# A change to a kernel

A Trainium2 kernel in raw Bass. Each change is traced through the code before it is run; then its result is given, and at the end why.

## The inputs

From the reference program:

~~~python
kernel_name = 'mk_decoder_postln_d1_seqx_r8_6a964c'
~~~

The reference program's inputs, by name, type and shape:

~~~text
x: float32 [4, 256, 256]
fside_BxS2xS2_0: float32 [4, 256, 256]
ctx_1024: float32 [4, 256, 128]
L0_attn_Lambda_unconstrained_re: float32 [32]
L0_attn_Lambda_im: float32 [32]
L0_attn_B_re: float32 [32, 256]
L0_attn_B_im: float32 [32, 256]
L0_attn_C_re: float32 [256, 32]
L0_attn_C_im: float32 [256, 32]
L0_attn_D: float32 [256]
L0_attn_log_Delta: float32 [64]
L0_ffn_gate_up_proj: float32 [8, 352, 256]
L0_ffn_down_proj: float32 [8, 256, 176]
L0_ffn_router_w: float32 [8, 256]
~~~

## The kernel

This version passes the check below. Parts that the changes do not touch are left out, as marked.

~~~python
from contextlib import ExitStack
import math
import concourse.bass as bass
from concourse import mybir
F32 = mybir.dt.float32
F32R = mybir.dt.float32r
BF16 = mybir.dt.bfloat16
I32 = mybir.dt.int32
U32 = mybir.dt.uint32
ALU = mybir.AluOpType
ACT = mybir.ActivationFunctionType
AX = mybir.AxisListType
P = 128
B = 4
S = 256
D = 256
TT = S // P
DC = D // P
# ... lines 19 to 21 left out
E = 8
H = 176
GU = 2 * H
# ... lines 25 to 27 left out
GUQ = GUW // 4
# ... lines 29 to 35 stand in the diff
NEG_BIAS = 0.01
# ... lines 37 to 44 left out
def decoder_block(nc, x, xT, wT, dwT, bT, c1, c2, params, d_rows, guT, dpT, out):
    with ExitStack() as ctx:
        def sb(name, shape, dt=F32):
            return ctx.enter_context(nc.sbuf_tensor(name, shape, dt))
        def sem(name):
            return ctx.enter_context(nc.semaphore(name))
        ps_gu = ctx.enter_context(nc.psum_tensor("ps_gu", [P, BANKS, 512], F32))
        ps_a = ctx.enter_context(nc.psum_tensor("ps_a", [P, 512], F32))
        ps_s = ctx.enter_context(nc.psum_tensor("ps_s", [P, 512], F32))
# ... lines 54 to 61 stand in the diff
        c1_raw, c2_raw = sb("c1_raw", [P, D]), sb("c2_raw", [P, D])
        cw1, cw2 = sb("cw1", [P, D]), sb("cw2", [P, D])
        d_raw, d_plus1 = sb("d_raw", [P, D]), sb("d_plus1", [P, D])
# ... lines 65 to 69 left out
        ident, ones = sb("ident", [P, P]), sb("ones", [P, P])
# ... lines 71 to 75 left out
        signs = sb("signs", [P, 3])
# ... lines 77 to 90 stand in the diff
        xs, ws = sb("xs", [P, DC, S]), sb("ws", [P, DC, 2 * I2])
        qmax, qsc, qinv = sb("qmax", [P, 4]), sb("qsc", [P, 4]), sb("qinv", [P, 4])
# ... lines 93 to 109 stand in the diff
        gap, half_tanh = sb("gap", [P, TT]), sb("half_tanh", [P, TT])
        one_hot = sb("one_hot", [P, 2, TT, E])
        both, apart = sb("both", [P, TT, E]), sb("apart", [P, TT, E])
        combine = sb("combine", [P, TT, E])
# ... lines 114 to 123 stand in the diff
            sem(n) for n in ("delta_ready", "ln_ready", "decay_log_ready", "decay_ready", "cycles_ready",
                             "trig_ready", "table_ready"))
        dve_chain, act_chain, pool_chain = sem("dve_chain"), sem("act_chain"), sem("pool_chain")
        guh_ready = sem("guh_ready")
        (p_done, z_ready, zc_ready, zs_ready, y_done, ures_ready, var1_ready, rstd1_ready, x1_ready, x1T_done,
         w_max_done, ratio_ready, smooth_ready, xs_ready, ws_ready, xsT_done, wsT_done, qsx_ready, qsw_ready,
         xqr_ready, wqr_ready, xqT_done, wqT_done, xq_ready, wq_ready, h_done, rows_done, rows_ready,
# ... lines 131 to 165 stand in the diff
                sp.dma_start(w_feat[:], wT[b].rearrange("(c p) o -> p c o", p=P)).then_inc(l_w, 16)
            def load_down(b):
                if b > 0:
                    sp.wait_ge(as2_ready, b)
                sp.dma_start(dw_feat[:], dwT[b]).then_inc(l_dw, 16)
            def store(b, t):
                sp.wait_ge(y3_ready, b * TT + t + 1)
                sp.dma_start(out[b, t * P:(t + 1) * P], y3[:, t]).then_inc(stored[t], 16)
            sp.dma_start(par[:], params).then_inc(l_par, 16)
            load_tokens(0)
            sp.dma_start(c1_raw[:], c1).then_inc(l_c, 16)
            sp.dma_start(c2_raw[:], c2).then_inc(l_c, 16)
# ... lines 178 to 190 stand in the diff
                    load_gate_up(b + 2)
# ... lines 192 to 196 left out
            for t in range(TT):
                sp.wait_ge(stored[t], 16 * (B + 1))
        @block.tensor
        def _(pe):
# ... lines 201 to 204 left out
            def gate_up(b, k):
                t, e = divmod(k, E)
                if k == 0:
                    pe.wait_ge(x2hi_ready, b + 1)
                    pe.wait_ge(x2lo_ready, b + 1)
# ... lines 210 to 217 stand in the diff
                for c in range(DC):
                    tok, col = slice(t * P, (t + 1) * P), slice(lo + e * GU, E + (e + 1) * GU)
                    last = split_matmul(ps_gu[:, k % BANKS, lo:E + GU], x2_hi[:, c, tok], x2_lo[:, c, tok],
# ... lines 221 to 227 left out
            def hid_transpose(b, t, g):
# ... lines 229 to 243 stand in the diff
                    pe.wait_ge(moe_read, b * TT + t)
                for c in range(lo, hi):
                    last = split_matmul(ps_out[:, 0:D], hid_hi[:, c], hid_lo[:, c], dp_hi[:, c], dp_lo[:, c],
# ... lines 247 to 249 left out
            def transpose_to(dst, src, done):
                for i, block_ in enumerate(src):
                    last = pe.transpose(dst[:, i * P:(i + 1) * P], block_, ident[:])
                last.then_inc(done, 1)
            def blocks(a, rows, cols):
                return [a[:, r, c * P:(c + 1) * P] for c in range(cols) for r in range(rows)]
            def row_broadcast(dst, columns, done):
                for i in range(2):
# ... lines 258 to 278 stand in the diff
                pe.wait_ge(ws_ready, b + 1)
                transpose_to(ps_a, blocks(ws, DC, 2), wsT_done)
            def quant_transpose(b):
                pe.wait_ge(xqr_ready, b + 1)
                transpose_to(ps_b, blocks(xq_r, TT, DC), xqT_done)
                pe.wait_ge(wqr_ready, b + 1)
                transpose_to(ps_a, blocks(wq_r, 2, DC), wqT_done)
            def expert_in(b):
# ... lines 287 to 294 left out
            def smooth2_transpose(b):
                pe.wait_ge(as2_ready, b + 1)
                transpose_to(ps_a, [as2[:, t * P:(t + 1) * P] for t in range(TT)], as2T_done)
                transpose_to(ps_b, [dws2[:, c * P:(c + 1) * P] for c in range(DC)], dws2T_done)
            def quant2_transpose(b):
                pe.wait_ge(aqr_ready, b + 1)
                transpose_to(ps_a, [aq_r[:, t] for t in range(TT)], aqT_done)
                pe.wait_ge(dqr_ready, b + 1)
                transpose_to(ps_b, [dq_r[:, c] for c in range(DC)], dqT_done)
            def expert_out(b):
                pe.wait_ge(aq_ready, b + 1)
                pe.wait_ge(dq_ready, b + 1)
                for t in range(TT):
                    last = pe.matmul(ps_a[:, t * D:(t + 1) * D], aq[:, t * P:(t + 1) * P], dq[:],
                                     start=True, stop=True)
                last.then_inc(out2_done, 1)
                row_broadcast(ps_b, qsc2[:, 2:4], rows2_done)
            def x2_transpose(b):
                pe.wait_ge(x2_ready, b + 1)
                transpose_to(ps_b, blocks(x2, TT, DC), x2T_done)
            def keep_busy(n):
                for _ in range(n):
                    pe.matmul(ps_gu[:, BANKS - 1, 0:P], ones[:], ones[:], start=True, stop=True)
            def body(m, b, s):
# ... lines 319 to 342 stand in the diff
                    if b is not None and k == 9:
                        quant2_transpose(b)
                    if m is not None and k == 10:
                        down(m, 0, 2)
                    if b is not None and k == 10:
                        expert_out(b)
                    if s is not None and k == 11:
# ... lines 350 to 361 stand in the diff
                if b is not None:
                    gate_up(b, 0)
# ... lines 364 to 368 left out
                if b is not None:
                    gate_up(b, 1)
                if m is not None:
                    down(m, 1, 2)
# ... lines 373 to 386 stand in the diff
            body(B - 1, None, None)
        @block.scalar
        def _(act):
            steps = [0]
            def then(ins):
                steps[0] += 1
                ins.then_inc(act_chain, 1)
                act.wait_ge(act_chain, steps[0])
            def silu(b, k):
                act.wait_ge(gu_done, b * SLOTS + k + 1)
                act.activation(sil[:, k % BANKS], ps_gu[:, k % BANKS, E:E + H], ACT.Silu).then_inc(sil_ready, 1)
            def hid_hi_copy(b, t, g):
                lo, hi = GROUPS[g]
# ... lines 400 to 405 stand in the diff
                    last = act.activation(xs[:, c], ps_s[:, c * S:(c + 1) * S], ACT.Copy,
# ... lines 407 to 413 left out
            def quant_x(b):
                act.wait_ge(qsx_ready, b + 1)
                for t in range(TT):
                    last = act.activation(xq_r[:, t], ps_b[:, t * D:(t + 1) * D], ACT.Identity,
                                          scale=qinv[:, t:t + 1], bias=round_bias[:])
                last.then_inc(xqr_ready, 1)
# ... lines 420 to 425 left out
            def unround_x(b):
                act.wait_ge(xqT_done, b + 1)
                act.activation(xq[:], ps_b[:].rearrange("p (c s) -> p c s", c=DC), ACT.Identity,
                               bias=unround_bias[:]).then_inc(xq_ready, 1)
# ... lines 430 to 433 left out
            def rows_copy(b):
                act.wait_ge(rows_done, b + 1)
# ... lines 436 to 442 stand in the diff
                    last = act.activation(aq_r[:, t], ps_a[:, t * I2:(t + 1) * I2], ACT.Identity,
                                          scale=qinv2[:, t:t + 1], bias=round_bias[:])
                last.then_inc(aqr_ready, 1)
            def unround2(b):
                act.wait_ge(aqT_done, b + 1)
                act.activation(aq[:], ps_a[:, 0:S], ACT.Identity, bias=unround_bias[:]).then_inc(aq_ready, 1)
                act.wait_ge(dqT_done, b + 1)
# ... lines 450 to 456 stand in the diff
                    act.wait_ge(gu_done, b * SLOTS)
                act.activation(x2_hi[:], ps_b[:].rearrange("p (c s) -> p c s", c=DC),
                               ACT.Copy).then_inc(x2hi_ready, 1)
# ... lines 460 to 464 left out
            def gap_tanh(b):
                act.wait_ge(gap_ready, b + 1)
                act.activation(half_tanh[:], gap[:], ACT.Tanh, scale=0.5).then_inc(tanh_ready, 1)
            def body(m, b, s):
# ... lines 469 to 516 left out
            act.activation(sv[:, 2:3], sv[:, 1:2], ACT.Ln, bias=1.0).then_inc(ln_ready, 1)
            act.wait_ge(cycles_ready, 1)
            act.activation(sin_t[:], cyc[:, 4], ACT.Sin, scale=TWO_PI)
# ... lines 520 to 536 stand in the diff
            x2_hi_copy(0)
# ... lines 538 to 549 left out
        def _(pool):
            steps = [0]
            def then(ins):
                steps[0] += 1
                ins.then_inc(pool_chain, 1)
                pool.wait_ge(pool_chain, steps[0])
            def restart():
# ... lines 557 to 571 stand in the diff
                pool.tensor_tensor(rs[:, 1], rs[:, 0], minus_half[:], ALU.pow).then_inc(ready, 1)
            def smoothing(b):
                pool.wait_ge(ratio_ready, b + 1)
                pool.tensor_tensor(smooth[:, 1], ratio[:], half_pair[:, 1], ALU.pow).then_inc(inverse_ready, 1)
                pool.tensor_tensor(smooth[:, 0], ratio[:], half_pair[:, 0], ALU.pow).then_inc(smooth_ready, 1)
            def smoothing2(b):
# ... lines 578 to 589 stand in the diff
                    pool.wait_ge(moe_read, TT * b)
                pool.tensor_tensor(x2_res[:], x2[:], ones[:, 0:1].broadcast_to([P, TT, D]),
                                   ALU.mult).then_inc(x2res_ready, 1)
            def rstd_out(b, t):
                pool.wait_ge(var3_ready, b * TT + t + 1)
                column = [rs3[:, t, i:i + 1] for i in range(4)]
                pool.tensor_tensor(column[2], mv3[:, t, 0:1], minus_one[:], ALU.mult)
                then(pool.tensor_tensor(column[0], mv3[:, t, 1:2], ln_eps[:, 0:1], ALU.add))
# ... lines 598 to 619 stand in the diff
                    keep_x2(b)
# ... lines 621 to 644 left out
            pool.tensor_tensor(sv[:, 3:4], euler[:], par[:, 2:3], ALU.pow).then_inc(delta_ready, 1)
            pool.wait_ge(decay_log_ready, 1)
            pool.tensor_tensor(sv[:, 7:8], euler[:], sv[:, 6:7], ALU.pow).then_inc(decay_ready, 1)
            pool.wait_ge(l_d, 16)
            then(pool.tensor_scalar(d_plus1[:], d_raw[:], 1.0, 1.0, ALU.mult, ALU.add))
            pool.wait_ge(l_c, 32)
            pool.tensor_scalar(cw1[:], c1_raw[:], signs[:, 0:1], 1.0, ALU.mult, ALU.mult)
# ... lines 652 to 658 stand in the diff
                pool.wait_ge(guh_ready, q + 1)
# ... lines 660 to 677 stand in the diff
            restart()
            with pool.Fori(1, B - 1) as b:
                body(b - 1, b, b + 1)
# ... lines 681 to 684 left out
        def _(dve):
            steps = [0]
            def then(ins):
                steps[0] += 1
                ins.then_inc(dve_chain, 1)
                dve.wait_ge(dve_chain, steps[0])
# ... lines 691 to 693 left out
            def hidden(b, k):
                t, e = divmod(k, E)
                dve.wait_ge(sil_ready, b * SLOTS + k + 1)
                group = {0: 0, 2: 1, 5: 2}.get(e)
                if group is not None and t > 0:
                    dve.wait_ge(hidT_done, b * TT * NG + (t - 1) * NG + group + 1)
                dve.scalar_tensor_tensor(hid[:, e * H:(e + 1) * H], sil[:, k % BANKS], combine[:, t, e:e + 1],
                                         ps_gu[:, k % BANKS, E + H:E + GU], ALU.mult, ALU.mult).then_inc(hid_ready, 1)
            def hid_lo_sub(b, t, g):
# ... lines 703 to 709 stand in the diff
                ins = dve.tensor_tensor(s3[:, t], ps_out[:, 0:D], x2_res[:, t], ALU.add)
# ... lines 711 to 719 left out
            def weight_max(b):
                dve.wait_ge(l_w, 16 * (b + 1))
                then(dve.tensor_reduce(amax_w[:, 0:DC], w_feat[:], AX.X, ALU.max, apply_absolute_value=True))
                then(dve.tensor_scalar(amax_w[:, 0:DC], amax_w[:, 0:DC], Q_EPS, None, ALU.max))
                dve.reciprocal(rec_w[:, 0:DC], amax_w[:, 0:DC])
            def weight_max2(b):
                dve.wait_ge(l_dw, 16 * (b + 1))
                then(dve.tensor_reduce(amax_w[:, DC:DC + 1], dw_feat[:], AX.X, ALU.max, apply_absolute_value=True))
                then(dve.tensor_scalar(amax_w[:, DC:DC + 1], amax_w[:, DC:DC + 1], Q_EPS, None, ALU.max))
# ... lines 729 to 741 stand in the diff
                then(last)
                for t in range(TT):
                    last = dve.bn_aggr(mv[:, t], st[:, t])
                last.then_inc(ready, 1)
# ... lines 746 to 763 stand in the diff
                then(dve.tensor_reduce(amax_x[:], ps_s[:].rearrange("p (c s) -> p c s", c=DC), AX.X, ALU.max,
# ... lines 765 to 775 left out
            def gate_up_scale(b):
                dve.wait_ge(h_done, b + 1)
                dve.wait_ge(rows_ready, b + 1)
                dve.scalar_tensor_tensor(gate[:], ps_b[:, 0:S], qsc[:, 2:3], scale_rows[:], ALU.mult,
                                         ALU.mult).then_inc(gate_ready, 1)
                then(dve.scalar_tensor_tensor(up[:], ps_b[:, S:2 * S], qsc[:, 3:4], scale_rows[:], ALU.mult,
# ... lines 782 to 788 stand in the diff
            def smooth2_both(b):
                dve.wait_ge(inverse2_ready, b + 1)
                dve.tensor_scalar(as2[:], act2[:], smooth2[:, 1:2], None, ALU.mult)
                dve.wait_ge(smooth2_ready, b + 1)
                dve.tensor_scalar(dws2[:], dw_feat[:], smooth2[:, 0:1], None, ALU.mult).then_inc(as2_ready, 1)
            def quant_scales2(b):
# ... lines 795 to 801 left out
                dve.reciprocal(qinv2[:], qsc2[:]).then_inc(qsc2_ready, 1)
                dve.wait_ge(qsc2_ready, b + 1)
                for c in range(DC):
                    last = dve.tensor_scalar(dq_r[:, c], ps_b[:, c * I2:(c + 1) * I2], qinv2[:, 2 + c:3 + c],
                                             ROUND, ALU.mult, ALU.add)
                last.then_inc(dqr_ready, 1)
            def expert_sum(b):
# ... lines 809 to 819 stand in the diff
            def x2_norm(b):
# ... lines 821 to 827 left out
            def x2_lo_sub(b):
                dve.wait_ge(x2hi_ready, b + 1)
                dve.tensor_tensor(x2_lo[:], ps_b[:].rearrange("p (c s) -> p c s", c=DC), x2_hi[:],
                                  ALU.subtract).then_inc(x2lo_ready, 1)
            def route_top(b):
                dve.wait_ge(gu_done, b * SLOTS + 1)
# ... lines 834 to 838 left out
                dve.tensor_tensor(gap[:], top[:, :, 0], top[:, :, 1], ALU.subtract).then_inc(gap_ready, 1)
# ... lines 840 to 850 left out
            def route_shares(b):
                dve.wait_ge(tanh_ready, b + 1)
# ... lines 853 to 856 left out
            def body(m, b, s):
# ... lines 858 to 892 stand in the diff
                        smooth_ratio(s)
# ... lines 894 to 918 left out
            def column(i):
                return sv[:, i:i + 1]
            def tables():
# ... lines 922 to 932 left out
                dve.tensor_scalar(column(6), column(5), delta, -1.0, ALU.mult, ALU.mult).then_inc(decay_log_ready, 1)
# ... lines 934 to 946 left out
                dve.tensor_tensor(cyc[:, 4], cyc[:, 3], cyc[:, 0], ALU.subtract).then_inc(cycles_ready, 1)
                then(dve.tensor_scalar(cyc[:, 2], cyc[:, 1], ROUND, ROUND, ALU.add, ALU.subtract))
                dve.tensor_tensor(cyc[:, 5], cyc[:, 1], cyc[:, 2], ALU.subtract).then_inc(cycles_ready, 1)
# ... lines 950 to 961 left out
                c_1, s_1 = cos_t[:, 1:2], sin_t[:, 1:2]
                dve.tensor_scalar(column(28), column(24), c_1, column(22), ALU.mult, ALU.add)
# ... lines 964 to 971 stand in the diff
                dve.tensor_tensor(gu_lo[:, :, cols], gu_raw[:, :, cols], gu_hi[:, :, cols],
                                  ALU.subtract).then_inc(gul_ready, 1)
            tables()
# ... lines 975 to 985 stand in the diff
# ... lines 986 to 988 left out
            for h in range(2):
# ... lines 990 to 1018 stand in the diff
            with dve.Fori(1, B - 1) as b:
                body(b - 1, b, b + 1)
# ... lines 1021 to 1023 left out
def kernel(x, fside_BxS2xS2_0, ctx_1024, L0_attn_Lambda_unconstrained_re, L0_attn_Lambda_im, L0_attn_B_re,
# ... lines 1025 to 1034 left out
    gate_up = np.asarray(L0_ffn_gate_up_proj).reshape(E * GU, D)
# ... lines 1036 to 1058 left out
~~~

## The check

Each version is built for the chip and then run in the instruction-level simulator with its race detector on. The run must end, and the outputs must be finite and agree with the reference within bounds. A version can fail by a data race, a semaphore race, a deadlock, NaN or inf, wrong values, a read of memory that it has not written, or a refusal by the build. The simulator fills memory that was never written with NaN and refuses most reads of bytes that still belong to an earlier tile.

## Change 1, to the kernel above

~~~diff
--- before.py
+++ after.py
@@ -29,7 +29,6 @@
 SLOTS = TT * E
 BANKS = 3
 GROUPS = [(0, 4), (4, 8), (8, HC)]
-BUSY = {2: 0, 4: 3, 8: 11, 9: 6, 10: 3, 11: 14, SLOTS: 0, SLOTS + 1: 4}
 EXPERTS_OF_GROUP = [-(-hi * P // H) for _, hi in GROUPS]
 LN_EPS = 1e-5
 SSM_EPS = 1e-4
@@ -54,8 +53,9 @@
         ps_b = ctx.enter_context(nc.psum_tensor("ps_b", [P, 512], F32))
         ps_tr = ctx.enter_context(nc.psum_tensor("ps_tr", [P, 512], F32))
         ps_out = ctx.enter_context(nc.psum_tensor("ps_out", [P, 512], F32))
-        u_tok = sb("u_tok", [P, TT, D])
-        u_feat = sb("u_feat", [P, DC, S])
+        ps_state = [ps_s, ps_out, ps_gu[:, 0], ps_gu[:, 1]]
+        tokens = sb("tokens", [P, B, TT, D])
+        u_feat = sb("u_feat", [P, B, DC, S])
         w_feat = sb("w_feat", [P, DC, 2 * I2])
         dw_feat = sb("dw_feat", [P, D])
         bt = sb("bt", [P, DC, P])
@@ -77,14 +77,13 @@
         euler = sb("euler", [P, 1])
         round_bias, unround_bias = sb("round_bias", [P, 1]), sb("unround_bias", [P, 1])
         sv = sb("sv", [P, 32])
-        cyc = sb("cyc", [P, 6, S])
+        scratch = sb("scratch", [P, 6 * S])
+        cyc = scratch[:].rearrange("p (i s) -> p i s", i=6)
         cos_t, sin_t = sb("cos_t", [P, S]), sb("sin_t", [P, S])
-        table_t, table = sb("table_t", [P, S]), sb("table", [P, S])
-        v_in, z = sb("v_in", [P, S]), sb("z", [P, S])
-        zc, zs = sb("zc", [P, S]), sb("zs", [P, S])
-        u_res = sb("u_res", [P, TT, D])
-        s1, x1 = sb("s1", [P, TT, D]), sb("x1", [P, TT, D])
-        st1, mv1, rs1 = sb("st1", [P, TT, 6]), sb("mv1", [P, TT, 2]), sb("rs1", [P, 2, TT])
+        table = sb("table", [P, S])
+        v_in, z = sb("v_in", [P, S]), sb("z", [P, B, S])
+        zc, zs = sb("zc", [P, B, S]), sb("zs", [P, B, S])
+        st1, mv1, rs1 = sb("st1", [P, B, TT, 6]), sb("mv1", [P, B, TT, 2]), sb("rs1", [P, B, 2, TT])
         amax_w, rec_w = sb("amax_w", [P, DC + 1]), sb("rec_w", [P, DC + 1])
         amax_x, ratio = sb("amax_x", [P, DC]), sb("ratio", [P, DC])
         smooth = sb("smooth", [P, 2, DC])
@@ -93,17 +92,17 @@
         xq_r, wq_r = sb("xq_r", [P, TT, D]), sb("wq_r", [P, 2, D])
         xq, wq = sb("xq", [P, DC, S], BF16), sb("wq", [P, DC, 2 * I2], BF16)
         scale_rows = sb("scale_rows", [P, S])
-        gate, up, sgate, act2 = (sb(n, [P, S]) for n in ("gate", "up", "sgate", "act2"))
+        gate, up, act2 = (sb(n, [P, S]) for n in ("gate", "up", "act2"))
         amax_a, ratio2 = sb("amax_a", [P, 1]), sb("ratio2", [P, 1])
         smooth2 = sb("smooth2", [P, 2])
         as2, dws2 = sb("as2", [P, S]), sb("dws2", [P, D])
         qmax2, qsc2, qinv2 = sb("qmax2", [P, 4]), sb("qsc2", [P, 4]), sb("qinv2", [P, 4])
         aq_r, dq_r = sb("aq_r", [P, TT, I2]), sb("dq_r", [P, DC, I2])
         aq, dq = sb("aq", [P, S], BF16), sb("dq", [P, D], BF16)
-        scale_rows2 = sb("scale_rows2", [P, D])
-        y2, s2, x2 = sb("y2", [P, TT, D]), sb("s2", [P, TT, D]), sb("x2", [P, TT, D])
+        s2, x2 = sb("s2", [P, TT, D]), sb("x2", [P, TT, D])
         st2, mv2, rs2 = sb("st2", [P, TT, 6]), sb("mv2", [P, TT, 2]), sb("rs2", [P, 2, TT])
         x2_hi, x2_lo = sb("x2_hi", [P, DC, S], F32R), sb("x2_lo", [P, DC, S], F32R)
+        x1_now = sb("x1_now", [P, TT, D])
         x1_res, x2_res = sb("x1_res", [P, TT, D]), sb("x2_res", [P, TT, D])
         logits, top = sb("logits", [P, TT, E]), sb("top", [P, TT, 8])
         top_at, top_no = sb("top_at", [P, TT, 8], U32), sb("top_no", [P, TT, 2])
@@ -114,10 +113,12 @@
         sil = sb("sil", [P, BANKS, H])
         hid = sb("hid", [P, EH])
         hid_hi, hid_lo = sb("hid_hi", [P, HC, P], F32R), sb("hid_lo", [P, HC, P], F32R)
+        hid_copy = scratch[:, 0:1024].rearrange("p (i n) -> p i n", i=2)
         s3, y3 = sb("s3", [P, TT, D]), sb("y3", [P, TT, D])
         st3, mv3, rs3 = sb("st3", [P, TT, 6]), sb("mv3", [P, TT, 2]), sb("rs3", [P, TT, 4])
         l_par, l_bt, l_c, l_d, l_gu, l_dp = (sem(n) for n in ("l_par", "l_bt", "l_c", "l_d", "l_gu", "l_dp"))
-        l_uf, l_ut, l_w, l_dw = (sem(n) for n in ("l_uf", "l_ut", "l_w", "l_dw"))
+        l_w, l_dw = sem("l_w"), sem("l_dw")
+        l_uf, l_ut = [sem(f"l_uf{b}") for b in range(B)], [sem(f"l_ut{b}") for b in range(B)]
         consts_ready, cw_ready, gul_ready, gul2_ready, dph_ready, dpl_ready = (
             sem(n) for n in ("consts_ready", "cw_ready", "gul_ready", "gul2_ready", "dph_ready", "dpl_ready"))
         delta_ready, ln_ready, decay_log_ready, decay_ready, cycles_ready, trig_ready, table_ready = (
@@ -131,35 +132,50 @@
          gate_ready, sgate_ready, ratio2_ready, smooth2_ready, as2_ready, as2T_done, dws2T_done, qsc2_ready,
           aqr_ready, dqr_ready, aqT_done, dqT_done, aq_ready, dq_ready, out2_done, rows2_done,
          rows2_ready, var2_ready, rstd2_ready, x2_ready, x2T_done, x2hi_ready, x2lo_ready, x2res_ready,
-         sum1_ready, sum2_ready, x1res_ready, inverse_ready, inverse2_ready, gap_ready, tanh_ready) = (sem(n) for n in (
+         sum1_ready, sum2_ready, l_now, l_res, inverse_ready, inverse2_ready, gap_ready, tanh_ready) = (sem(n) for n in (
              "p_done z_ready zc_ready zs_ready y_done ures_ready var1_ready rstd1_ready x1_ready x1T_done "
              "w_max_done ratio_ready smooth_ready xs_ready ws_ready xsT_done wsT_done qsx_ready qsw_ready "
              "xqr_ready wqr_ready xqT_done wqT_done xq_ready wq_ready h_done rows_done rows_ready "
              "gate_ready sgate_ready ratio2_ready smooth2_ready as2_ready as2T_done dws2T_done qsc2_ready "
              "aqr_ready dqr_ready aqT_done dqT_done aq_ready dq_ready out2_done rows2_done "
              "rows2_ready var2_ready rstd2_ready x2_ready x2T_done x2hi_ready x2lo_ready x2res_ready "
-             "sum1_ready sum2_ready x1res_ready inverse_ready inverse2_ready gap_ready tanh_ready").split())
+             "sum1_ready sum2_ready l_now l_res inverse_ready inverse2_ready gap_ready tanh_ready").split())
         gu_done, sil_ready, hid_ready = sem("gu_done"), sem("sil_ready"), sem("hid_ready")
-        hidT_done, hid_hi_ready, hid_lo_ready = (
-            sem(n) for n in ("hidT_done", "hid_hi_ready", "hid_lo_ready"))
+        hidT_done, hid_hi_ready = sem("hidT_done"), sem("hid_hi_ready")
+        hid_copied, hid_lo_pool, hid_lo_dve = (sem(n) for n in ("hid_copied", "hid_lo_pool", "hid_lo_dve"))
         moe_done, moe_read, var3_ready, rstd3_ready, y3_ready = (
             sem(n) for n in ("moe_done", "moe_read", "var3_ready", "rstd3_ready", "y3_ready"))
         stored = [sem("stored0"), sem("stored1")]
         NG = len(GROUPS)
+        BY_POOL = [(0, 0), (0, 1), (1, 0)]
+        ALL = [(t, g) for t in range(TT) for g in range(NG)]
+        BY_DVE = [x for x in ALL if x not in BY_POOL]
+        def count_of(group, groups, b):
+            return b * len(groups) + groups.index(group) + 1
+        def wait_low_part(engine, b, group):
+            if group in BY_POOL:
+                engine.wait_ge(hid_lo_pool, count_of(group, BY_POOL, b))
+            else:
+                engine.wait_ge(hid_lo_dve, count_of(group, BY_DVE, b))
         def first(b):
             return isinstance(b, int) and b == 0
         block = ctx.enter_context(nc.Block())
         @block.sync
         def _(sp):
             def load_tokens(b):
-                if b > 0:
-                    sp.wait_ge(p_done, b)
-                sp.dma_start(u_feat[:], xT[b].rearrange("(c p) s -> p c s", p=P)).then_inc(l_uf, 16)
+                sp.dma_start(u_feat[:, b], xT[b].rearrange("(c p) s -> p c s", p=P)).then_inc(l_uf[b], 16)
                 if b == 0:
                     sp.dma_start(bt[:], bT.rearrange("(c p) m -> p c m", p=P)).then_inc(l_bt, 16)
+                sp.dma_start(tokens[:, b], x[b].rearrange("(t p) d -> p t d", p=P)).then_inc(l_ut[b], 16)
+            def bring_x1(b):
+                sp.wait_ge(x1_ready, b + 1)
+                sp.wait_ge(x1T_done, b)
+                sp.dma_start(x1_now[:], tokens[:, b]).then_inc(l_now, 16)
+            def bring_residual(b):
+                sp.wait_ge(x1_ready, b + 1)
                 if b > 0:
-                    sp.wait_ge(ures_ready, b)
-                sp.dma_start(u_tok[:], x[b].rearrange("(t p) d -> p t d", p=P)).then_inc(l_ut, 16)
+                    sp.wait_ge(sum2_ready, b)
+                sp.dma_start(x1_res[:], tokens[:, b]).then_inc(l_res, 16)
             def load_gate_up(b):
                 if b > 0:
                     sp.wait_ge(ws_ready, b)
@@ -178,13 +194,15 @@
             sp.dma_start(d_raw[:], d_rows).then_inc(l_d, 16)
             load_gate_up(0)
             load_down(0)
+            for b in range(1, B):
+                load_tokens(b)
             sp.dma_start(gu_raw[:], guT.rearrange("(c p) m -> p c m", p=P)).then_inc(l_gu, 16)
-            load_tokens(1)
             sp.dma_start(dp_raw[:], dpT.rearrange("(c p) m -> p c m", p=P)).then_inc(l_dp, 16)
             load_gate_up(1)
             for b in range(B):
-                if b + 2 < B:
-                    load_tokens(b + 2)
+                bring_residual(b)
+                if b > 0 and b + 1 < B:
+                    bring_x1(b + 1)
                 if b + 1 < B:
                     load_down(b + 1)
                 if b + 2 < B:
@@ -210,8 +228,9 @@
                     if first(b):
                         pe.wait_ge(gul_ready, 1)
                 if k == 1 and first(b):
-                    pe.wait_ge(gul_ready, 3)
-                    pe.wait_ge(gul2_ready, 1)
+                    pe.wait_ge(gul2_ready, 2)
+                if k == 6:
+                    pe.wait_ge(gul_ready, 2)
                 if k >= BANKS:
                     pe.wait_ge(hid_ready, b * SLOTS + k - BANKS + 1)
                 lo = 0 if k == 0 else E
@@ -229,15 +248,17 @@
                 lo, hi = GROUPS[g]
                 pe.wait_ge(hid_ready, b * SLOTS + t * E + EXPERTS_OF_GROUP[g])
                 n = t * NG + g
-                if n > 0:
-                    pe.wait_ge(hid_lo_ready, b * TT * NG + n)
+                if n > 0 and ALL[n - 1] in BY_POOL:
+                    pe.wait_ge(hid_copied, count_of(ALL[n - 1], BY_POOL, b))
+                elif n > 0:
+                    pe.wait_ge(hid_lo_dve, count_of(ALL[n - 1], BY_DVE, b))
                 for c in range(lo, hi):
                     last = pe.transpose(ps_tr[:, (c - lo) * P:(c - lo + 1) * P], hid[:, c * P:(c + 1) * P],
                                         ident[:])
                 last.then_inc(hidT_done, 1)
             def down(b, t, g):
                 lo, hi = GROUPS[g]
-                pe.wait_ge(hid_lo_ready, b * TT * NG + t * NG + g + 1)
+                wait_low_part(pe, b, (t, g))
                 if g == 0 and t == 0:
                     pe.wait_ge(dpl_ready, 1)
                 if g == 0 and t > 0:
@@ -258,21 +279,26 @@
                     last = pe.transpose(dst[:, i * P:(i + 1) * P], columns[:, i:i + 1].broadcast_to([P, P]), ident[:])
                 last.then_inc(done, 1)
             def state_in(b):
-                pe.wait_ge(l_uf, 16 * (b + 1))
+                pe.wait_ge(l_uf[b], 16)
                 for c in range(DC):
-                    last = pe.matmul(ps_s[:, 0:S], bt[:, c], u_feat[:, c], start=(c == 0), stop=(c == DC - 1))
+                    last = pe.matmul(ps_state[b][:, 0:S], bt[:, c], u_feat[:, b, c], start=(c == 0),
+                                     stop=(c == DC - 1))
                 last.then_inc(p_done, 1)
             def state_out(b):
                 pe.wait_ge(zc_ready, b + 1)
                 pe.wait_ge(zs_ready, b + 1)
                 for t in range(TT):
-                    pe.matmul(ps_s[:, t * D:(t + 1) * D], zc[:, t * P:(t + 1) * P], cw1[:], start=True, stop=False)
-                    last = pe.matmul(ps_s[:, t * D:(t + 1) * D], zs[:, t * P:(t + 1) * P], cw2[:],
-                                     start=False, stop=True)
+                    y, step = ps_state[b][:, t * D:(t + 1) * D], slice(t * P, (t + 1) * P)
+                    pe.matmul(y, zc[:, b, step], cw1[:], start=True, stop=False)
+                    last = pe.matmul(y, zs[:, b, step], cw2[:], start=False, stop=True)
                 last.then_inc(y_done, 1)
             def x1_transpose(b):
-                pe.wait_ge(x1_ready, b + 1)
-                transpose_to(ps_s, blocks(x1, TT, DC), x1T_done)
+                if isinstance(b, int) and b < 2:
+                    pe.wait_ge(x1_ready, b + 1)
+                    transpose_to(ps_s, blocks(tokens[:, b], TT, DC), x1T_done)
+                else:
+                    pe.wait_ge(l_now, 16 * (b - 1))
+                    transpose_to(ps_s, blocks(x1_now, TT, DC), x1T_done)
             def smooth_transpose(b):
                 pe.wait_ge(xs_ready, b + 1)
                 transpose_to(ps_b, blocks(xs, DC, TT), xsT_done)
@@ -319,24 +345,18 @@
                 for k in range(1, SLOTS):
                     if m is not None and k > 1:
                         gate_up(m, k)
-                    elif b is not None and k in BUSY:
-                        keep_busy(BUSY[k])
-                    if s is not None and k == 1:
-                        state_in(s)
                     if b is not None and k == 3:
                         quant_transpose(b)
                     if b is not None and k == 4:
                         expert_in(b)
                     if m is not None and k == 4:
                         hid_transpose(m, 0, 0)
-                    if s is not None and k == 5:
-                        state_out(s)
                     if m is not None and k == 7:
                         hid_transpose(m, 0, 1)
+                    if b is not None and k == 8:
+                        smooth2_transpose(b)
                     if m is not None and k == 8:
                         down(m, 0, 0)
-                    if b is not None and k == 8:
-                        smooth2_transpose(b)
                     if m is not None and k == 9:
                         hid_transpose(m, 0, 2)
                         down(m, 0, 1)
@@ -350,12 +370,8 @@
                         x1_transpose(s)
                     if m is not None and k == 11:
                         hid_transpose(m, 1, 0)
-                if b is not None and m is None:
-                    keep_busy(BUSY[SLOTS])
                 if b is not None:
                     x2_transpose(b)
-                if b is not None and m is None:
-                    keep_busy(BUSY[SLOTS + 1])
                 if m is not None:
                     hid_transpose(m, 1, 1)
                     down(m, 1, 0)
@@ -373,14 +389,33 @@
             pe.wait_ge(l_bt, 16)
             pe.wait_ge(consts_ready, 1)
             state_in(0)
-            keep_busy(27)
+            state_in(1)
+            keep_busy(20)
             pe.wait_ge(cw_ready, 1)
             state_out(0)
-            keep_busy(12)
+            state_in(2)
+            state_out(1)
+            state_in(3)
             x1_transpose(0)
-            keep_busy(9)
+            state_out(2)
             smooth_transpose(0)
-            body(None, 0, 1)
+            state_out(3)
+            quant_transpose(0)
+            keep_busy(3)
+            expert_in(0)
+            keep_busy(20)
+            smooth2_transpose(0)
+            keep_busy(6)
+            quant2_transpose(0)
+            keep_busy(3)
+            expert_out(0)
+            keep_busy(14)
+            x1_transpose(1)
+            x2_transpose(0)
+            keep_busy(4)
+            gate_up(0, 0)
+            smooth_transpose(1)
+            gate_up(0, 1)
             with pe.Fori(1, B - 1) as b:
                 body(b - 1, b, b + 1)
             body(B - 2, B - 1, None)
@@ -400,6 +435,9 @@
                 act.wait_ge(hidT_done, b * TT * NG + t * NG + g + 1)
                 act.activation(hid_hi[:, lo:hi], ps_tr[:, 0:(hi - lo) * P].rearrange("p (c m) -> p c m", m=P),
                                ACT.Copy).then_inc(hid_hi_ready, 1)
+                if (t, g) in BY_POOL:
+                    act.activation(hid_copy[:, g, 0:(hi - lo) * P], ps_tr[:, 0:(hi - lo) * P],
+                                   ACT.Copy).then_inc(hid_copied, 1)
             def smooth_x(b):
                 act.wait_ge(inverse_ready, b + 1)
                 for c in range(DC):
@@ -436,7 +474,7 @@
                 act.activation(scale_rows[:], ps_a[:, 0:S], ACT.Copy).then_inc(rows_ready, 1)
             def expert_silu(b):
                 act.wait_ge(gate_ready, b + 1)
-                act.activation(sgate[:], gate[:], ACT.Silu).then_inc(sgate_ready, 1)
+                act.activation(act2[:], gate[:], ACT.Silu).then_inc(sgate_ready, 1)
             def quant_a(b):
                 act.wait_ge(qsc2_ready, b + 1)
                 for t in range(TT):
@@ -450,7 +488,7 @@
                 act.activation(dq[:], ps_b[:, 0:D], ACT.Identity, bias=unround_bias[:]).then_inc(dq_ready, 1)
             def rows2_copy(b):
                 act.wait_ge(rows2_done, b + 1)
-                act.activation(scale_rows2[:], ps_b[:, 0:D], ACT.Copy).then_inc(rows2_ready, 1)
+                act.activation(scale_rows[:], ps_b[:, 0:D], ACT.Copy).then_inc(rows2_ready, 1)
             def x2_hi_copy(b):
                 act.wait_ge(x2T_done, b + 1)
                 if not first(b):
@@ -520,17 +558,21 @@
             act.wait_ge(cycles_ready, 2)
             act.activation(cos_t[:], cyc[:, 5], ACT.Sin, scale=TWO_PI).then_inc(trig_ready, 1)
             act.activation(half_tanh[:, 0:1], sv[:, 0:1], ACT.Silu)
-            act.wait_ge(l_gu, 16)
-            for q in range(4):
+            def gate_up_hi(q):
                 cols = slice(q * GUQ, (q + 1) * GUQ)
                 act.activation(gu_hi[:, :, cols], gu_raw[:, :, cols], ACT.Copy).then_inc(guh_ready, 1)
             smooth_x(0)
+            act.wait_ge(l_gu, 16)
+            gate_up_hi(0)
+            gate_up_hi(1)
+            quant_x(0)
+            gate_up_hi(2)
+            unround_x(0)
+            gate_up_hi(3)
+            rows_copy(0)
+            expert_silu(0)
             act.wait_ge(l_dp, 16)
             act.activation(dp_hi[:], dp_raw[:], ACT.Copy).then_inc(dph_ready, 1)
-            quant_x(0)
-            unround_x(0)
-            rows_copy(0)
-            expert_silu(0)
             quant_a(0)
             unround2(0)
             rows2_copy(0)
@@ -557,15 +599,15 @@
                 pool.sem_clear(pool_chain)
                 steps[0] = 0
             def residual(b):
-                pool.wait_ge(l_ut, 16 * (b + 1))
-                if not first(b):
-                    pool.wait_ge(var1_ready, b)
-                for t in range(TT):
-                    last = pool.tensor_tensor(u_res[:, t], u_tok[:, t], d_plus1[:], ALU.mult)
+                pool.wait_ge(l_ut[b], 16)
+                for t in range(TT):
+                    last = pool.tensor_tensor(tokens[:, b, t], tokens[:, b, t], d_plus1[:], ALU.mult)
                 last.then_inc(ures_ready, 1)
             def zs_product(b):
                 pool.wait_ge(z_ready, b + 1)
-                pool.tensor_tensor(zs[:], z[:], sin_t[:], ALU.mult).then_inc(zs_ready, 1)
+                pool.tensor_tensor(zs[:, b], z[:, b], sin_t[:], ALU.mult).then_inc(zs_ready, 1)
+            def rstd1(b):
+                rstd(b + 1, var1_ready, mv1[:, b], rs1[:, b], rstd1_ready)
             def rstd(n, var_ready, mv, rs, ready):
                 pool.wait_ge(var_ready, n)
                 then(pool.tensor_tensor(rs[:, 0], mv[:, :, 1], ln_eps[:], ALU.add))
@@ -578,12 +620,11 @@
                 pool.wait_ge(ratio2_ready, b + 1)
                 pool.tensor_tensor(smooth2[:, 1:2], ratio2[:], half_pair[:, 1, 0:1], ALU.pow).then_inc(inverse2_ready, 1)
                 pool.tensor_tensor(smooth2[:, 0:1], ratio2[:], half_pair[:, 0, 0:1], ALU.pow).then_inc(smooth2_ready, 1)
-            def keep_x1(b):
-                pool.wait_ge(x1_ready, b + 1)
-                if not first(b):
-                    pool.wait_ge(sum2_ready, b)
-                pool.tensor_tensor(x1_res[:], x1[:], ones[:, 0:1].broadcast_to([P, TT, D]),
-                                   ALU.mult).then_inc(x1res_ready, 1)
+            def hid_lo_sub(b, t, g):
+                lo, hi = GROUPS[g]
+                pool.wait_ge(hid_copied, count_of((t, g), BY_POOL, b))
+                pool.tensor_tensor(hid_lo[:, lo:hi], hid_copy[:, g, 0:(hi - lo) * P].rearrange("p (c m) -> p c m", m=P),
+                                   hid_hi[:, lo:hi], ALU.subtract).then_inc(hid_lo_pool, 1)
             def keep_x2(b):
                 pool.wait_ge(x2_ready, b + 1)
                 if not first(b):
@@ -598,22 +639,20 @@
                 then(pool.tensor_tensor(column[1], column[0], minus_half[:, 0:1], ALU.pow))
                 pool.tensor_tensor(column[3], column[1], column[2], ALU.mult).then_inc(rstd3_ready, 1)
             def body(m, b, s):
-                if s is not None:
-                    residual(s)
-                if s is not None:
-                    zs_product(s)
+                if m is not None:
+                    hid_lo_sub(m, 0, 0)
                 if b is not None:
                     smoothing2(b)
-                if s is not None:
-                    rstd(s + 1, var1_ready, mv1, rs1, rstd1_ready)
+                if m is not None:
+                    hid_lo_sub(m, 0, 1)
                 if m is not None:
                     rstd_out(m, 0)
                 if b is not None:
                     rstd(b + 1, var2_ready, mv2, rs2, rstd2_ready)
+                if m is not None:
+                    hid_lo_sub(m, 1, 0)
                 if s is not None:
                     smoothing(s)
-                if s is not None:
-                    keep_x1(s)
                 if m is not None:
                     rstd_out(m, 1)
                 if b is not None:
@@ -652,7 +691,10 @@
             pool.tensor_scalar(cw2[:], c2_raw[:], -2.0, 1.0, ALU.mult, ALU.mult).then_inc(cw_ready, 1)
             residual(0)
             zs_product(0)
-            rstd(1, var1_ready, mv1, rs1, rstd1_ready)
+            residual(1)
+            zs_product(1)
+            rstd1(0)
+            zs_product(2)
             def down_lo(lo, hi):
                 return pool.tensor_tensor(dp_lo[:, lo:hi], dp_raw[:, lo:hi], dp_hi[:, lo:hi], ALU.subtract)
             def gate_up_lo(q):
@@ -660,18 +702,20 @@
                 cols = slice(q * GUQ, (q + 1) * GUQ)
                 pool.tensor_tensor(gu_lo[:, :, cols], gu_raw[:, :, cols], gu_hi[:, :, cols],
                                    ALU.subtract).then_inc(gul2_ready, 1)
+            residual(2)
             smoothing(0)
-            keep_x1(0)
-            residual(1)
-            zs_product(1)
+            zs_product(3)
+            rstd1(1)
+            residual(3)
+            rstd1(2)
             gate_up_lo(2)
+            rstd1(3)
             smoothing2(0)
-            rstd(2, var1_ready, mv1, rs1, rstd1_ready)
+            gate_up_lo(1)
             pool.wait_ge(dph_ready, 1)
             down_lo(0, 3)
             rstd(1, var2_ready, mv2, rs2, rstd2_ready)
             smoothing(1)
-            keep_x1(1)
             down_lo(3, 8)
             down_lo(8, HC).then_inc(dpl_ready, 1)
             keep_x2(0)
@@ -703,7 +747,7 @@
                 lo, hi = GROUPS[g]
                 dve.wait_ge(hid_hi_ready, b * TT * NG + t * NG + g + 1)
                 dve.tensor_tensor(hid_lo[:, lo:hi], ps_tr[:, 0:(hi - lo) * P].rearrange("p (c m) -> p c m", m=P),
-                                  hid_hi[:, lo:hi], ALU.subtract).then_inc(hid_lo_ready, 1)
+                                  hid_hi[:, lo:hi], ALU.subtract).then_inc(hid_lo_dve, 1)
             def moe_sum(b, t):
                 dve.wait_ge(moe_done, b * TT + t + 1)
                 dve.wait_ge(x2res_ready, b + 1)
@@ -729,13 +773,11 @@
                 dve.reciprocal(rec_w[:, DC:DC + 1], amax_w[:, DC:DC + 1])
             def state_scan(b):
                 dve.wait_ge(p_done, b + 1)
-                then(dve.tensor_tensor(v_in[:], ps_s[:, 0:S], table[:], ALU.mult))
-                if not first(b):
-                    dve.wait_ge(zs_ready, b)
-                dve.tensor_tensor_scan(z[:], sv[:, 7:8].broadcast_to([P, S]), v_in[:], 0.0, ALU.mult,
+                then(dve.tensor_tensor(v_in[:], ps_state[b][:, 0:S], table[:], ALU.mult))
+                dve.tensor_tensor_scan(z[:, b], sv[:, 7:8].broadcast_to([P, S]), v_in[:], 0.0, ALU.mult,
                                        ALU.add).then_inc(z_ready, 1)
                 dve.wait_ge(z_ready, b + 1)
-                dve.tensor_tensor(zc[:], z[:], cos_t[:], ALU.mult).then_inc(zc_ready, 1)
+                dve.tensor_tensor(zc[:, b], z[:, b], cos_t[:], ALU.mult).then_inc(zc_ready, 1)
             def statistics(s, st, mv, ready):
                 for t in range(TT):
                     last = dve.bn_stats(st[:, t], s[:, t])
@@ -746,18 +788,17 @@
             def state_sum(b):
                 dve.wait_ge(y_done, b + 1)
                 dve.wait_ge(ures_ready, b + 1)
-                dve.tensor_tensor(s1[:], ps_s[:].rearrange("p (t d) -> p t d", t=TT), u_res[:],
-                                  ALU.add).then_inc(sum1_ready, 1)
+                dve.tensor_tensor(tokens[:, b], ps_state[b].rearrange("p (t d) -> p t d", t=TT)
+                                  if b > 1 else ps_state[b][:].rearrange("p (t d) -> p t d", t=TT),
+                                  tokens[:, b], ALU.add).then_inc(sum1_ready, 1)
             def state_statistics(b):
                 dve.wait_ge(sum1_ready, b + 1)
-                statistics(s1, st1, mv1, var1_ready)
+                statistics(tokens[:, b], st1[:, b], mv1[:, b], var1_ready)
             def x1_norm(b):
                 dve.wait_ge(rstd1_ready, b + 1)
-                if not first(b):
-                    dve.wait_ge(x1res_ready, b)
-                for t in range(TT):
-                    last = dve.tensor_scalar(x1[:, t], s1[:, t], mv1[:, t, 0:1], rs1[:, 1, t:t + 1],
-                                             ALU.subtract, ALU.mult)
+                for t in range(TT):
+                    last = dve.tensor_scalar(tokens[:, b, t], tokens[:, b, t], mv1[:, b, t, 0:1],
+                                             rs1[:, b, 1, t:t + 1], ALU.subtract, ALU.mult)
                 last.then_inc(x1_ready, 1)
             def smooth_ratio(b):
                 dve.wait_ge(x1T_done, b + 1)
@@ -782,7 +823,7 @@
                                               ALU.mult))
             def expert_act(b):
                 dve.wait_ge(sgate_ready, b + 1)
-                then(dve.tensor_tensor(act2[:], sgate[:], up[:], ALU.mult))
+                then(dve.tensor_tensor(act2[:], act2[:], up[:], ALU.mult))
                 then(dve.tensor_reduce(amax_a[:], act2[:], AX.X, ALU.max, apply_absolute_value=True))
                 then(dve.scalar_tensor_tensor(ratio2[:], amax_a[:], Q_EPS, rec_w[:, DC:DC + 1], ALU.max, ALU.mult))
                 dve.tensor_scalar(ratio2[:], ratio2[:], Q_EPS * Q_EPS, None, ALU.max).then_inc(ratio2_ready, 1)
@@ -809,11 +850,11 @@
                 dve.wait_ge(out2_done, b + 1)
                 dve.wait_ge(rows2_ready, b + 1)
                 for t in range(TT):
-                    last = dve.scalar_tensor_tensor(y2[:, t], ps_a[:, t * D:(t + 1) * D], qsc2[:, t:t + 1],
-                                                    scale_rows2[:], ALU.mult, ALU.mult)
+                    last = dve.scalar_tensor_tensor(s2[:, t], ps_a[:, t * D:(t + 1) * D], qsc2[:, t:t + 1],
+                                                    scale_rows[:], ALU.mult, ALU.mult)
                 then(last)
-                dve.wait_ge(x1res_ready, b + 1)
-                dve.tensor_tensor(s2[:], y2[:], x1_res[:], ALU.add).then_inc(sum2_ready, 1)
+                dve.wait_ge(l_res, 16 * (b + 1))
+                dve.tensor_tensor(s2[:], s2[:], x1_res[:], ALU.add).then_inc(sum2_ready, 1)
             def expert_statistics(b):
                 dve.wait_ge(sum2_ready, b + 1)
                 statistics(s2, st2, mv2, var2_ready)
@@ -858,35 +899,22 @@
                 for k in range(3, SLOTS):
                     if m is not None:
                         hidden(m, k - 1)
-                    if s is not None and k == 3:
-                        state_scan(s)
                     if b is not None and k == 5:
                         gate_up_scale(b)
-                    if m is not None and k == 5:
-                        hid_lo_sub(m, 0, 0)
                     if b is not None and k == 6:
                         expert_act(b)
-                    if s is not None and k == 6:
-                        state_sum(s)
                     if b is not None and k == 7:
                         smooth2_both(b)
-                    if s is not None and k == 7:
-                        state_statistics(s)
-                    if m is not None and k == 8:
-                        hid_lo_sub(m, 0, 1)
                     if b is not None and k == 8:
                         quant_scales2(b)
+                    if s is not None and k == 9:
+                        weight_max(s)
                     if m is not None and k == 9:
                         hid_lo_sub(m, 0, 2)
-                    if s is not None and k == 10:
-                        weight_max(s)
-                        x1_norm(s)
                     if m is not None and k == 11:
                         moe_sum(m, 0)
                     if b is not None and k == 11:
                         expert_sum(b)
-                    if m is not None and k == 12:
-                        hid_lo_sub(m, 1, 0)
                     if b is not None and k == 12:
                         expert_statistics(b)
                     if s is not None and k == 13:
@@ -964,8 +992,8 @@
                 then(dve.tensor_scalar(column(29), column(25), c_1, column(23), ALU.mult, ALU.subtract))
                 dve.scalar_tensor_tensor(column(30), column(25), s_1, column(28), ALU.mult, ALU.add)
                 then(dve.scalar_tensor_tensor(column(31), column(24), s_1, column(29), ALU.mult, ALU.subtract))
-                then(dve.tensor_scalar(table_t[:], cos_t[:], column(30), None, ALU.mult))
-                then(dve.scalar_tensor_tensor(table[:], sin_t[:], column(31), table_t[:], ALU.mult, ALU.add))
+                then(dve.tensor_scalar(v_in[:], cos_t[:], column(30), None, ALU.mult))
+                then(dve.scalar_tensor_tensor(table[:], sin_t[:], column(31), v_in[:], ALU.mult, ALU.add))
             def gate_up_lo(q):
                 dve.wait_ge(guh_ready, q + 1)
                 cols = slice(q * GUQ, (q + 1) * GUQ)
@@ -975,11 +1003,15 @@
             state_scan(0)
             weight_max(0)
             weight_max2(0)
+            state_scan(1)
             state_sum(0)
             state_statistics(0)
+            state_scan(2)
             x1_norm(0)
+            state_sum(1)
             smooth_ratio(0)
-            gate_up_lo(0)
+            state_statistics(1)
+            state_scan(3)
             dve.wait_ge(smooth_ready, 1)
             for c in range(DC):
                 last = dve.tensor_scalar(ws[:, c], w_feat[:, c], smooth[:, 0, c:c + 1], None, ALU.mult)
@@ -990,29 +1022,32 @@
                 last = dve.tensor_scalar(wq_r[:, h], ps_a[:, h * D:(h + 1) * D], qinv[:, 2 + h:3 + h], ROUND,
                                          ALU.mult, ALU.add)
             last.then_inc(wqr_ready, 1)
+            state_sum(2)
             dve.wait_ge(wqT_done, 1)
             dve.tensor_scalar(wq[:], ps_a[:].rearrange("p (c s) -> p c s", c=DC), -ROUND, None,
                               ALU.add).then_inc(wq_ready, 1)
+            state_statistics(2)
+            gate_up_scale(0)
+            state_sum(3)
+            expert_act(0)
+            x1_norm(1)
+            smooth2_both(0)
+            state_statistics(3)
+            quant_scales2(0)
+            x1_norm(2)
+            x1_norm(3)
             weight_max(1)
-            state_scan(1)
-            gate_up_lo(1)
-            gate_up_scale(0)
-            expert_act(0)
-            smooth2_both(0)
-            quant_scales2(0)
-            state_sum(1)
-            state_statistics(1)
             expert_sum(0)
             expert_statistics(0)
-            x1_norm(1)
             x2_norm(0)
+            gate_up_lo(0)
+            x2_lo_sub(0)
             smooth_ratio(1)
-            x2_lo_sub(0)
-            gate_up_lo(3)
             route_top(0)
             route_shares(0)
             hidden(0, 0)
             quant_scales(1)
+            gate_up_lo(3)
             hidden(0, 1)
             weight_max2(1)
             restart()
~~~

### Trace

1. Hunks in order.
- Constants: BUSY is removed.
- PSUM/SBUF: ps_state maps batches 0..3 to ps_s, ps_out, ps_gu bank 0 and ps_gu bank 1. tokens and u_feat hold four batches.
- scratch carries cyc and later hid_copy. table_t, u_res, s1, x1, sgate, scale_rows2 and y2 go. z, zc, zs, st1, mv1 and rs1 grow a batch index. x1_now is new.
- Semaphores: l_uf and l_ut are per batch; l_now, l_res, hid_copied, hid_lo_pool and hid_lo_dve are new.
- SP: all token loads come up front, with bring_residual and bring_x1 as SBUF copies.
- PE: new gul waits, hid_transpose and down waits by group, state_in/state_out for all batches in the prologue, and a prologue written out.
- ACT: second copy hid_copy for BY_POOL groups, expert_silu into act2, rows2 into scale_rows, gate_up_hi interleaved.
- Pool: in-place residual, rstd1, hid_lo_sub for three groups, keep_x1 removed, new prologue order.
- DVE: in-place state_sum and x1_norm, new prologue order, state work leaves body.

2. Does SBUF still fit? Printed tensors, bytes per partition: three gate-up buffers of 2*2824*4 = 22592 (taking GUW as E + E*GU) give 67776; three down buffers of 11264 give 33792; tokens and u_feat 16384; w_feat, dw_feat, bt 4096; c and d buffers 6144; ident, ones 1024; scratch 6144; cos, sin, table, v_in 4096; z, zc, zs 12288; xs to wq 10240; scale_rows, gate, up, act2 4096; as2 to dq 5120; s2, x2, x2_hi, x2_lo 8192; x1_now and the residuals 6144; sil 2112; hid, hid_hi, hid_lo 16896; s3, y3 4096. The sum is 208640. The Trainium skill's SBUF page gives about 208 KiB usable. That leaves about 4,200 bytes for [P, small] tensors, of which the printed ones need well under 2 KiB. Some declarations are left out, so the total cannot be closed exactly; nothing printed exceeds the space.

3. Can hid_copy overwrite live cyc data? ACT is the writer of hid_copy, which lies on cyc rows 0 to 3; ACT itself reads only cyc[:, 4] and cyc[:, 5], and DVE's uses of rows 0 to 3 are covered by `act.wait_ge(cycles_ready, 2)`. The slot for g=0 is reused by (1,0). PE passes down(m,0,0), which waits on hid_lo_pool, at k=8, before hid_transpose(m,1,0) at k=11, and ACT follows hidT_done. Closed by wait_low_part.

4. Group counts: for batch 0, hid_copied/hid_lo_pool values are 1, 2, 3 for (0,0), (0,1), (1,0). hid_lo_dve values are 1, 2, 3 for (0,2), (1,1), (1,2). For batch 1 they are 4..6. Each producer increments in that order. ps_tr after a BY_POOL group has only ACT as reader, and PE waits hid_copied. These agree.

5. Does x1_transpose find its data? For batches 0 and 1 it waits x1_ready and reads tokens. Loop trips have s = 2 and 3, waiting l_now 16 and 32; bring_x1(2) and bring_x1(3) supply them in order. The reuse of x1_now is guarded by `sp.wait_ge(x1T_done, b)`, values 2 and 3. The SP stores between them are left out, so their effect on this order is not judged.

6. PE and DVE prologue, first part. PE: state_in(0), state_in(1), state_out(0), state_in(2), state_out(1), state_in(3), x1_transpose(0). DVE: scan(0), scan(1), state_sum(0), statistics(0), giving var1_ready 1. Then scan(2) with p_done 3, x1_norm(0), state_sum(1), smooth_ratio(0), statistics(1) giving var1_ready 2, scan(3) with p_done 4. Pool: zs(0), residual(1), zs(1), rstd1(0) on var1_ready 1, zs(2), residual(2), smoothing(0) on ratio_ready 1, zs(3), rstd1(1) on var1_ready 2, residual(3). Every wait here has its producer ahead of it.

7. Do the bank uses collide? The keep_busy writes go to ps_gu bank 2, while state 2 and 3 use banks 0 and 1. state_out(b) overwrites the bank only after zc_ready b+1, and DVE increments that after its v_in read. In-place tokens updates are handed over by ures_ready, sum1_ready and rstd1_ready. No unordered pair appears in this stretch.

8. Second part. DVE: quantisation of batch 0, state_sum(2) on y_done 3, wq, state_statistics(2) giving var1_ready 3, gate_up_scale(0), state_sum(3) on y_done 4. PE reaches state_out(3) because zs(3) is already issued. Then expert_act(0) gives ratio2_ready 1, and x1_norm(1) needs rstd1_ready 2, which is met. Pool meanwhile passes rstd1(2) on var1_ready 3 and gate_up_lo(2) on guh_ready 3, which ACT supplies with gate_up_hi(2) after quant_x(0).

9. Next instructions on each side. Pool has `rstd1(3)` and then `smoothing2(0)`. rstd1(3) is rstd(4, var1_ready, ...), so it begins with `pool.wait_ge(var_ready, 4)`. DVE has `smooth2_both(0)` and then `state_statistics(3)`. smooth2_both(0) begins with `dve.wait_ge(inverse2_ready, b + 1)`, value 1.

10. Could either wait be met elsewhere? statistics has one `last.then_inc(ready, 1)` per call, and batches 0, 1, 2 have been called, so var1_ready stands at 3. The only later increment is state_statistics(3), queued behind smooth2_both(0) on DVE. inverse2_ready is incremented only in smoothing2, which is queued behind rstd1(3) on Pool. Each engine runs its stream in order and stops at its wait. DVE waits for Pool at inverse2_ready 1 with value 0, and Pool waits for DVE at var1_ready 4 with value 3. Neither can advance.

11. Remaining places. act2 in place of sgate is read and rewritten by one elementwise multiply after sgate_ready. rows2_copy overwrites scale_rows after gate_up_scale, through the quantisation chain to out2. The x1_res reload waits sum2_ready. None fails before the stall.

12. Weighing: the cycle of steps 9 and 10 depends on static queue order and holds on every schedule, in the prologue. The SBUF total is tight but shows no overflow in printed lines, and no earlier race was found. The expected result is a hang with DVE stopped in smooth2_both(0) and Pool in rstd1(3).

Verdict before the run: it deadlocks (chance of passing: 3 in 100).

### Result

The version deadlocked.

~~~text
DeadlockException: Deadlock detected!
simulate(): machine quiescent with 76 timeline(s) still parked — deadlock:
  core 0 I-1161: parked on SemWait { wait: SyncWait { sync_type: semaphore, id: 168, ant_name: Some("qsc2_ready"), wait_mode: sem_ge_imm, wait_value: Some(1), wait_reg: None }, receive_overhead_ns: 8 }
  core 0 I-1544: parked on SemWait { wait: SyncWait { sync_type: semaphore, id: 139, ant_name: Some("var1_ready"), wait_mode: sem_ge_imm, wait_value: Some(4), wait_reg: None }, receive_overhead_ns: 35 }
[cut]
~~~

## Trying a fix

Steps 9 and 10 found it. The printed `var1_ready` wait for 4 is Pool's in `rstd1(3)`; the `qsc2_ready` wait for 1 is downstream of the stopped `smooth2_both(0)`. The message is cut before `inverse2_ready`. Pool must issue `smoothing2(0)` first; DVE's order can stay.

~~~diff
--- before.py
+++ after.py
@@ -710,6 +710,6 @@
             rstd1(2)
             gate_up_lo(2)
+            smoothing2(0)
             rstd1(3)
-            smoothing2(0)
             gate_up_lo(1)
             pool.wait_ge(dph_ready, 1)
~~~

`smoothing2(0)` needs only `ratio2_ready` 1, which `expert_act(0)` gives before `smooth2_both(0)`. DVE then reaches `state_statistics(3)`, Pool gets `var1_ready` 4, and `x1_norm(3)` follows. Counts and space stay the same, and the swapped calls share no tensor they write. The risk is a race or wait the stall hid, in the loop, the left-out stores or the `hid_copy` hand-over; the printed waits there appear ordered. Chance of passing: 85 in 100.

The patched version passed the check.

The run confirms that the swap of two Pool calls removes the stall, and that no fault behind it shows in the simulator; the patched version was not run on a chip. The patch cures the fault and adds no wait. It gives up no part of the change: `rstd1(3)` only stands one call later in Pool's queue. Issuing `state_statistics(3)` before `smooth2_both(0)` on DVE would also break the cycle.

## Why change 1 failed

The code decides the case: each stream stops at its `wait_ge`, and the only increment that either wait lacks lies behind the other. Before the change, Pool issued `smoothing2(0)` ahead of `rstd(2, var1_ready, ...)`, and DVE issued `smooth2_both(0)` ahead of `state_statistics(1)`, so the two queues agreed. A chip would hang too, since the Trainium skill's page "Debugging Trainium Hangs" names unsatisfiable semaphore waits as a cause (not run).

The trace in hindsight. Steps 9 and 10 decided the case, and they hold: the message confirms the Pool half, and the patched version, which differs only in this order, confirms the pair. The space sum of step 2 recounts to 208640 bytes, about 4,200 under the usable space. It rested partly on declarations and a `GUW` that are left out; that the program was built and simulated settles that it fits. Step 5 left open the SP stores; the pass settles that they stop nothing in the simulator. The trace named no second fault, and none showed.

To carry over. When a change reorders work by hand on two or more engines, list each engine's waits and increments in queue order and look for a cycle in which each wait needs an increment queued behind another wait of the cycle, such as `rstd1(3)` before `smoothing2(0)` against `smooth2_both(0)` before `state_statistics(3)`.
